# A change to a kernel

A Trainium2 kernel in raw Bass. Each change is traced through the code before it is run; then its result is given, and at the end why.

## The inputs

The reference program's inputs, by name, type and shape:

~~~text
L0_attn_x: float32 [4, 256, 256]
L0_attn_Wq: float32 [256, 256]
L0_attn_Wkv_down: float32 [64, 256]
L0_attn_Wk_up: float32 [256, 64]
L0_attn_Wv_up: float32 [256, 64]
L0_attn_Wo: float32 [256, 256]
L0_ffn_w_fc: float32 [1024, 256]
L0_ffn_w_proj: float32 [256, 1024]
~~~

## The kernel

This version passes the check below. Parts that the changes do not touch are left out, as marked.

~~~python
import concourse.bass as bass
from concourse import mybir
from contextlib import ExitStack
B, T, C, L, H, F = 4, 256, 256, 64, 16, 1024
HD = C // H
P = 128
WINDOW, SINK = 64, 4
TT_ = T // P
CC = C // P
FC = F // P
G = 4
NT = H // G
BLK = 64
VW = HD + 1
QB = 128.0
LN_EPS, FFN_EPS = 1e-5, 1e-6
BIAS_ROWS = BLK + 2 * H + SINK
# ... lines 18 to 21 left out
def layer_kernel(nc, x, wq, wkv, wku, wvu, wo, wfc, wproj, c_idf, c_idh, c_idb, c_mask0, c_mask1,
# ... lines 23 to 27 left out
    AX = mybir.AxisListType
    ctx = ExitStack()
    with ctx:
        def sb(name, shape, dt):
            return ctx.enter_context(nc.sbuf_tensor(name, shape, dt))
        def sem(name):
            return ctx.enter_context(nc.semaphore(name))
        idf = sb("idf", [P, P], fp32)
# ... lines 36 to 40 left out
        bias = sb("bias", [BIAS_ROWS, 2 * H + 1, P], bf16)
# ... lines 42 to 46 left out
        neghalf = sb("neghalf", [P, 5], fp32)
# ... lines 48 to 55 left out
        wkvT = sb("wkvT", [P, 2, CC, L], fp16)
# ... lines 57 to 70 left out
        sq = sb("sq", [P, 5], fp32)
        rsq = sb("rsq", [P, 5], fp32)
        root = sb("root", [P, 5], fp32)
        sc = sb("sc", [P, 5], fp32)
        rr = sb("rr", [P, 2], fp32)
        un = sb("un", [P, 2], fp32)
        xin = sb("xin", [P, TT_, C], fp32)
        st1 = sb("st1", [P, TT_, 6], fp32)
        mv1 = sb("mv1", [P, TT_, 2], fp32)
        ve1 = sb("ve1", [P, TT_], fp32)
        rs1 = sb("rs1", [P, TT_], fp32)
        xn = sb("xn", [P, TT_, C], fp32)
        st2 = sb("st2", [P, TT_, 6], fp32)
        mv2 = sb("mv2", [P, TT_, 2], fp32)
        ve2 = sb("ve2", [P, TT_], fp32)
        rs2 = sb("rs2", [P, TT_], fp32)
        cx = sb("cx", [P, TT_, C], fp32)
        gx = sb("gx", [P, TT_], fp32)
        gxr = sb("gxr", [P, TT_], fp32)
        ga1 = sb("ga1", [P, TT_], fp32)
        a1 = sb("a1", [P, TT_], fp32)
        txs = sb("txs", [P, TT_, C], fp32)
        xhT = sb("xhT", [P, CC, T], fp16)
        xlT = sb("xlT", [P, CC, T], fp16)
        thT = sb("thT", [P, CC, T], fp16)
        tlT = sb("tlT", [P, CC, T], fp16)
# ... lines 97 to 115 left out
        E32 = sb("E32", [P, 2, 2, 2 * T], fp32)
        EH = sb("EH", [P, G, NT, T], fp16)
        EL = sb("EL", [P, G, NT, T], fp16)
        ES32 = sb("ES32", [H * SINK, T], fp32)
        ESH = sb("ESH", [H * SINK, T], fp16)
        ESL = sb("ESL", [H * SINK, T], fp16)
        rden = sb("rden", [P, TT_, H], fp32)
# ... lines 123 to 128 left out
        gl = sb("gl", [P, TT_, F], fp32)
# ... lines 130 to 133 left out
        nmh = sb("nmh", [P, TT_], fp32)
        ch = sb("ch", [P, TT_, F], fp32)
# ... lines 136 to 142 left out
        ring = [ctx.enter_context(nc.psum_tensor(f"ring{i}", [P, 2, 512], fp32)) for i in range(3)]
        aux = ctx.enter_context(nc.psum_tensor("aux", [P, 512], fp32))
        acc = ctx.enter_context(nc.psum_tensor("acc", [P, 512], fp32))
# ... lines 146 to 152 left out
        ld_x = stage("ld_x", 16); ld_res = stage("ld_res", 16); st_out = primed_stage("st_out", 16)
# ... lines 154 to 159 left out
        pool_pro = sem("pool_pro")
        tr_x = stage("tr_x", 1); mm_lat = stage("mm_lat", 1); mm_q = stage("mm_q", 1)
        mm_k = stage("mm_k", 1); mm_v = stage("mm_v", 1); mm_vs = stage("mm_vs", 1)
        xh_ok = stage("xh_ok", 1); xl_ok = stage("xl_ok", 1); th_ok = stage("th_ok", 1); tl_ok = stage("tl_ok", 1)
# ... lines 164 to 166 left out
        var1 = stage("var1", TT_); rstd1 = stage("rstd1", 1); xn_ok = stage("xn_ok", TT_)
        gx_ok = stage("gx_ok", TT_); tx_ok = stage("tx_ok", TT_); a1_ok = stage("a1_ok", 1)
        pool_f = stage("pool_f", 4)
        s1 = stage("s1", 6); s1s = stage("s1s", 1); red1 = primed_stage("red1", 6); red1s = stage("red1s", 1)
        m_ok = stage("m_ok", 2); mT = primed_stage("mT", 1); mT_ok = stage("mT_ok", 1)
        s2 = stage("s2", 4); s2s = primed_stage("s2s", 1); ex = primed_stage("ex", 4); exh = stage("exh", 4); el_ok = primed_stage("el_ok", 4); exs = stage("exs", 2); els = stage("els", 1)
        pv = primed_stage("pv", TT_); y_ok = stage("y_ok", TT_); tr_y = primed_stage("tr_y", 1)
# ... lines 174 to 178 left out
        DF, DB = 9, 11
        dve_f = stage("dve_f", DF); dve_b = stage("dve_b", DB)
        def wait(eng, st, b, k=None):
            s, per, start = st
            v = b * per + (per if k is None else k) + start
            if not isinstance(v, int) or v > start:
                eng.wait_ge(s, v)
        def wait_before(eng, st, b):
            wait(eng, st, b, 0)
        def wait_apart(eng, st, b, k=None):
            wait(eng, st, b, k)
            if not isinstance(b, int):
                eng.sem_inc(passed, 1)
        x_v = x.rearrange("b (i p) c -> b p i c", p=P)
        out_v = out.rearrange("b (i p) c -> b p i c", p=P)
# ... lines 194 to 201 stand in the diff
        NU = len(USES)
        assert NU % 3 == 0
        AT = {(n, i): u for u, (n, i, _) in enumerate(USES)}
        def take(eng, name, i, b, back, front):
            u = AT[(name, i)]
            v, cur = u, True
            while True:
# ... lines 209 to 221 left out
                for st, k in USES[v][2]:
                    if cur:
                        wait(eng, st, b + 1 if is_front else b, k)
                    elif is_front:
                        wait(eng, st, b, k)
                    else:
                        wait_before(eng, st, b)
# ... lines 229 to 238 stand in the diff
            sp.dma_start(idf[:], c_idf).then_inc(ld_id, 16)
            sp.dma_start(xin[:], x_v[0]).then_inc(ld_x[0], 16)
            sp.dma_start(wfc_r[:], wfc.rearrange("(c p) k -> p c k", p=P)).then_inc(ld_wf, 16)
            sp.dma_start(wpr_r[:], wproj.rearrange("(c p) k -> p c k", p=P)).then_inc(ld_wp, 16)
            for dst, src in ((rowlo, c_rowlo), (gmask, c_gmask), (vsmask, c_vsmask), (idh, c_idh), (VSH, c_vsones),
                             (idb, c_idb), (mask0, c_mask0), (mask1, c_mask1), (msink, c_msink), (mov, c_mov),
# ... lines 245 to 254 stand in the diff
                    wait(sp, o_ok, b)
                    sp.dma_start(out_v[b], ob[:]).then_inc(st_out[0], 16)
            schedule(sp, body)
            wait(sp, st_out, B - 1)
        @block.gpsimd
        def _(pool):
            for n, (dst, v) in enumerate(((neghalf, -0.5), (wsq, 0.0), (ones, 1.0), (BDH, 0.0), (BDL, 0.0),
                                          (VH, 1.0), (VL, 0.0), (VSL, 0.0))):
                nc.gpsimd.memset(dst[:], v).then_inc(memsets, 1)
# ... lines 264 to 273 stand in the diff
                wait(pool, exh, b, r + 1)
                if r == 0:
                    wait_before(pool, pv, b)
# ... lines 277 to 310 stand in the diff
                        wait(pool, pool_b, b, 3 * i + 1)
                        nc.gpsimd.tensor_tensor(rsh[:, i:i + 1], veh[:, i:i + 1], neghalf[:, 0:1], ALU.pow).then_inc(pool_b[0], 1)
                        wait(pool, pool_b, b, 3 * i + 2)
                        nc.gpsimd.tensor_tensor(ga2[:, i:i + 1], rsh[:, i:i + 1], gh[:, i:i + 1], ALU.mult).then_inc(pool_b[0], 1)
                        if i == 0:
# ... lines 316 to 321 stand in the diff
            for n, (dst, src) in enumerate(((wq_r[:], wq.rearrange("(c p) k -> p c k", p=P)), (wkv_r[:], wkv),
                                            (wku_r[:], wku.rearrange("(c p) k -> p c k", p=P)),
                                            (wvu_r[:], wvu.rearrange("(c p) k -> p c k", p=P)),
                                            (wo_r[:], wo.rearrange("(c p) k -> p c k", p=P)))):
                act.dma_start(dst, src).then_inc(ld_w[n], 16)
            for n, w in enumerate((wq_r, wkv_r, wku_r, wvu_r, wo_r)):
# ... lines 328 to 330 left out
                rows = w.shape[0]
# ... lines 332 to 335 left out
            for c in range(CC):
                nc.scalar.activation(wqT[:, 0, c, :, :, :], ring[0][:, c, 0:C].rearrange("p (h e) -> p h e", h=H).unsqueeze(2).to_broadcast([P, H, 2, HD]),
                                     ACT.Copy, scale=sc[:, 0:1]).then_inc(w_ev, 1)
            act.wait_ge(w_tr, 2)
            nc.scalar.activation(wkvT[:, 0], ring[1][:, 0, 0:CC * L].rearrange("p (c l) -> p c l", c=CC), ACT.Copy, scale=sc[:, 1:2]).then_inc(w_ev, 1)
            nc.scalar.activation(wkT[:, 0], ring[1][0:L, 1, 0:C].rearrange("p (h e) -> p h e", h=H).unsqueeze(2).to_broadcast([L, H, 2, HD]),
                                 ACT.Copy, scale=sc[0:L, 2:3]).then_inc(w_ev, 1)
# ... lines 343 to 350 stand in the diff
                        if i == 0:
                            wait(act, a1_ok, b)
# ... lines 353 to 377 stand in the diff
                    if back:
                        wait(act, mm_q, b)
                    nc.scalar.activation(xhT[:], src[:, 0, :].rearrange("p (c t) -> p c t", c=CC), ACT.Copy).then_inc(xh_ok[0], 1)
                    if back:
                        wait(act, fc, b)
# ... lines 383 to 394 stand in the diff
                    nc.scalar.activation(qh[:], ring[AT[("f_q", 0)] % 3][:].rearrange("p a n -> p (a n)"), ACT.Copy).then_inc(qh_ok[0], 1)
                    wait(act, mm_k, f)
                    if back:
                        wait(act, s2s, b)
                    nc.scalar.activation(KH[:].rearrange("p t n -> p (t n)"), ring[AT[("f_k", 0)] % 3][:].rearrange("p a n -> p (a n)"),
                                         ACT.Copy, scale=KV_SCALE).then_inc(kh_ok[0], 1)
# ... lines 401 to 405 left out
                    slot = ring[AT[("f_v", 0)] % 3]
# ... lines 407 to 431 left out
        def _(dve):
# ... lines 433 to 440 left out
            def scale_factors():
                dve.wait_ge(w_sqtot, 1)
                nc.vector.tensor_scalar(sq[:], acc[:, 0:10].rearrange("p (a c) -> p a c", a=5)[:, :, 0], LEAST, None, ALU.max).then_inc(bounds, 1)
                dve.wait_ge(roots, 1)
                nc.vector.tensor_scalar(sc[:], rsq[:], NORM, None, ALU.mult).then_inc(scales, 1)
                did_pro(nc.vector.tensor_scalar(rr[:, 0:1], root[:, 0:1], root[:, 2:3], 1.0 / (NORM ** 2 * HD ** 0.5), ALU.mult, ALU.mult))
                did_pro(nc.vector.tensor_scalar(rr[:, 1:2], root[:, 4:5], root[:, 3:4], NORM ** -2, ALU.mult, ALU.mult))
                settle_pro()
                nc.vector.tensor_scalar(un[:], rr[:], root[:, 1:2], 1.0 / (NORM * KV_SCALE), ALU.mult, ALU.mult).then_inc(undo, 1)
            def weight_low_halves():
                def low(ev, k, lo, src, hi):
                    dve.wait_ge(w_ev, ev)
                    nc.vector.scalar_tensor_tensor(out=lo, in0=src, scalar=sc[0:src.shape[0], k:k + 1], in1=hi,
                                                   op0=ALU.mult, op1=ALU.subtract).then_inc(w_lo, 1)
                for c in range(CC):
                    for d in range(2):
                        low(1 + c, 0, wqT[:, 1, c, :, d, :], ring[0][:, c, 0:C].rearrange("p (h e) -> p h e", h=H), wqT[:, 0, c, :, d, :])
                low(3, 1, wkvT[:, 1], ring[1][:, 0, 0:CC * L].rearrange("p (c l) -> p c l", c=CC), wkvT[:, 0])
                for d in range(2):
                    low(5, 2, wkT[:, 1, :, d, :], ring[1][0:L, 1, 0:C].rearrange("p (h e) -> p h e", h=H), wkT[:, 0, :, d, :])
                low(5, 3, wvT[:, 1], ring[1][0:L, 1, C:2 * C], wvT[:, 0])
                low(6, 4, woT[:, 1], ring[2][:, :, 0:C], woT[:, 0])
            def weight_sums():
                dve.wait_ge(ld_wf, 16)
                nc.vector.tensor_reduce(out=wsum[:, 0, :], in_=wfc_r[:], axis=AX.X, op=ALU.add,
                                        apply_absolute_value=True).then_inc(w_abs, 1)
# ... lines 467 to 476 left out
            def ternary(n):
# ... lines 478 to 480 left out
                nc.vector.scalar_tensor_tensor(out=tern[:, n], in0=w, scalar=thr[:, n:n + 1], in1=neg_t[:, n],
                                               op0=ALU.is_gt, op1=ALU.subtract).then_inc(w_tern, 1)
            def second_transposed():
# ... lines 484 to 497 stand in the diff
                        src = ring[AT[("p1", r)] % 3]
                        if r < 2:
                            nc.vector.tensor_reduce(out=mx[:, 0, 8 * r:8 * r + 8], in_=src[:].rearrange("p a (t k) -> p (a t) k", t=NT),
                                                    axis=AX.X, op=ALU.max).then_inc(red1[0], 1)
                        else:
                            gp, tp = divmod(r - 2, 2)
                            o = mx[:, 1, :].rearrange("p (g t) -> p g t", g=G)[:, 2 * gp:2 * gp + 2, 2 * tp:2 * tp + 2]
                            nc.vector.tensor_reduce(out=o, in_=src[:, :, 0:2 * (T - BLK)].rearrange("p a (t k) -> p a t k", t=2),
                                                    axis=AX.X, op=ALU.max).then_inc(red1[0], 1)
                    wait(dve, s1s, b)
                    nc.vector.tensor_reduce(out=flat(smx), in_=aux[:, 0:TT_ * H * SINK].rearrange("p (h s) -> p h s", s=SINK),
                                            axis=AX.X, op=ALU.max).then_inc(red1s[0], 1)
                    wait(dve, red1, b)
                    wait(dve, red1s, b)
                    did(nc.vector.tensor_tensor(flat(mm), flat(mx), flat(smx), ALU.max), "b")
                    settle("b")
                    wait_before(dve, mT, b)
                    nc.vector.tensor_scalar(mhl[:, :, 0, :], mm[:], -1.0, None, ALU.mult).then_inc(m_ok[0], 1)
                    wait(dve, m_ok, b, 1)
                    nc.vector.scalar_tensor_tensor(out=mhl[:, :, 1, :], in0=mm[:], scalar=-1.0, in1=mhl[:, :, 0, :],
                                                   op0=ALU.mult, op1=ALU.subtract).then_inc(m_ok[0], 1)
# ... lines 519 to 563 stand in the diff
                        for j in range(2):
                            did(nc.vector.bn_stats(sth[:, i, j, :], gl[:, i, 512 * j:512 * j + 512]), "b")
                        settle("b", wait_apart)
# ... lines 567 to 572 stand in the diff
                            wait_before(dve, a2_ok, b)
                        nc.vector.tensor_reduce(out=gh[:, i:i + 1], in_=ch[:, i, :], axis=AX.X, op=ALU.max,
                                                apply_absolute_value=True).then_inc(gh_ok[0], 1)
                        wait(dve, gh_ok, b, i + 1)
                        did(nc.vector.reciprocal(ghr[:, i:i + 1], gh[:, i:i + 1]), "b")
# ... lines 578 to 603 stand in the diff
                        ternary(0)
                    wait(dve, qh_ok, f)
# ... lines 606 to 608 left out
                    nc.vector.scalar_tensor_tensor(out=flat(Q), in0=qh[:], scalar=rowlo[:, 0:1],
                                                   in1=ring[AT[("f_q", 0)] % 3][:].rearrange("p a n -> p (a n)"),
                                                   op0=ALU.mult, op1=ALU.add).then_inc(q_ok[0], 1)
                    wait(dve, kh_ok, f)
                    nc.vector.scalar_tensor_tensor(out=flat(KL), in0=ring[AT[("f_k", 0)] % 3][:].rearrange("p a n -> p (a n)"), scalar=KV_SCALE,
                                                   in1=flat(KH), op0=ALU.mult, op1=ALU.subtract).then_inc(kl_ok[0], 1)
                    wait(dve, kl_ok, f)
                    for d, s in ((BDH, KH), (BDL, KL)):
                        o = flat(d).rearrange("p (t n) -> p t n", t=NT)
# ... lines 618 to 623 stand in the diff
                                                   op0=ALU.mult, op1=ALU.subtract).then_inc(v_ok[0], 1)
                    wait(dve, mm_vs, f)
                    nc.vector.scalar_tensor_tensor(out=vs32[:], in0=aux[0:H * SINK, 0:C].rearrange("p (h d) -> p h d", h=H), scalar=KV_SCALE,
                                                   in1=vsmask[:].unsqueeze(2).to_broadcast([H * SINK, H, HD]), op0=ALU.mult, op1=ALU.mult).then_inc(vs_ok[0], 1)
                    wait(dve, vs_ok, f, 1)
                    nc.vector.tensor_copy(VSH[:, :, 0:HD], vs32[:]).then_inc(vs_ok[0], 1)
                    wait(dve, vs_ok, f, 2)
                    nc.vector.tensor_tensor(VSL[:, :, 0:HD], vs32[:], VSH[:, :, 0:HD], ALU.subtract).then_inc(vs_ok[0], 1)
# ... lines 632 to 637 stand in the diff
                        nc.vector.tensor_tensor(t2l[:, i].rearrange("p k n -> p (k n)"), ring[AT[("t2T", i)] % 3][:].rearrange("p a n -> p (a n)"),
                                                t2h[:, i].rearrange("p k n -> p (k n)"), ALU.subtract).then_inc(t2l_ok[0], 1)
                    wait(dve, yh_ok, b)
                    wait_before(dve, mm_wo, b)
                    nc.vector.tensor_tensor(ylT[:], aux[:].rearrange("p (c t) -> p c t", c=CC), yhT[:], ALU.subtract).then_inc(yl_ok[0], 1)
                    wait(dve, mm_wo, b)
                    wait(dve, ld_res, b)
                    for i in range(TT_):
                        nc.vector.scalar_tensor_tensor(out=xat[:, i, :], in0=aux[:, i * C:(i + 1) * C], scalar=un[:, 1:2],
                                                       in1=xres[:, i, :], op0=ALU.mult, op1=ALU.add).then_inc(xa_ok[0], 1)
                    wait(dve, xa_ok, b)
                    wait_before(dve, st_out, b)
                    for i in range(TT_):
                        wait(dve, pr, b, i + 1)
# ... lines 652 to 658 stand in the diff
        def _(pe):
            def flat(t):
# ... lines 661 to 682 left out
            N_EV, N_LO = 6, 9
            HALVES = ((0, 0), (0, 1), (1, 0))
            def weight_totals():
                pe.wait_ge(w_abs, 1 + FC)
                pe.wait_ge(bounds, 1)
                nc.tensor.matmul(acc[:, 0:2 * FC], ones[:], flat(wsum), start=True, stop=True).then_inc(w_tot, 1)
            def weights():
# ... lines 690 to 700 left out
                for j, slot in enumerate((acc, aux)):
                    for k in range(4):
                        for c in range(CC):
                            last = nc.tensor.transpose(slot[:].bitcast(fp16)[:, k * C + c * P:k * C + (c + 1) * P],
                                                       tern[:, 1, c * F + (4 * j + k) * P:c * F + (4 * j + k + 1) * P], idh[:])
# ... lines 706 to 712 stand in the diff
                def fc_tile(i):
                    if i == 0:
                        wait(pe, th_ok, b); wait(pe, tl_ok, b)
                    s = slot("fc", i)
                    for n in range(2):
                        for m, (c, src) in enumerate([(c, src) for src in (thT, tlT) for c in range(CC)]):
# ... lines 719 to 724 stand in the diff
                        s = slot("p1", r)
                        q0, k0, heads, mask = (0, 0, range(NT), mask0) if r < 2 else (P, BLK, range(2 * (r % 2), 2 * (r % 2) + 2), mask1)
                        n, gp = mask.shape[1], (r if r < 2 else (r - 2) // 2)
                        for a in range(2):
                            nc.tensor.matmul(s[:, a, 0:n * len(heads)].rearrange("p (t k) -> p t k", t=len(heads)), idb[:],
                                             mask[:].unsqueeze(1).to_broadcast([P, len(heads), n]), start=True, stop=False, skip_group_check=True)
# ... lines 731 to 752 left out
                    for r in range(4):
                        gp, tp = divmod(r, 2)
# ... lines 755 to 762 left out
                        for j in range(2):
                            t = 2 * tp + j
                            for q0, n, k0 in ((0, P, 0), (P, BLK, BLK), (P + BLK, BLK, P)):
                                for K in (KH, KL):
                                    for a in range(2):
                                        g = 32 * (2 * gp + a)
# ... lines 769 to 793 stand in the diff
                        for n, (x_half, w_half) in enumerate(HALVES):
                            for c in range(CC):
                                last = nc.tensor.matmul(s[:, t // 2, (t % 2) * T:(t % 2 + 1) * T],
                                                        wqT[:, w_half, c, G * t:G * t + G].rearrange("p h d e -> p (h d e)"), (xhT, xlT)[x_half][:, c, :],
                                                        start=(n == 0 and c == 0), stop=(n == 2 and c == CC - 1), skip_group_check=True)
# ... lines 799 to 816 stand in the diff
                    wait(pe, els, b)
# ... lines 818 to 825 stand in the diff
                                             start=(n == 0), stop=False, skip_group_check=True)
                        for h in range(H):
                            t, g = divmod(h, G)
                            parts = ((0, P, 0, 0),) if i == 0 else ((0, BLK, P, 1), (BLK, BLK, P + BLK, 2))
                            for p0, m, q0, v in parts:
                                for e, w in ((EH, VH), (EH, VL), (EL, VH)):
# ... lines 832 to 840 left out
                if front:
# ... lines 842 to 853 left out
                    for j in range(3):
                        for n, (l_half, w_half) in enumerate(HALVES):
                            last = nc.tensor.matmul(s[:, j // 2, (j % 2) * C:(j % 2 + 1) * C], (latH, latL)[l_half][:, BLK * j:BLK * j + P],
                                                    wvT[:, w_half], start=(n == 0), stop=(n == 2), skip_group_check=True)
                    last.then_inc(mm_v[0], 1)
                    for n, (l_half, w_half) in enumerate(HALVES):
# ... lines 860 to 866 stand in the diff
                        wait(pe, t2, b, i + 1)
                        s = slot("t2T", i)
                        for k in range(FC):
                            last = nc.tensor.transpose(s[:, k // 4, (k % 4) * P:(k % 4 + 1) * P], t2s[:, i, k * P:(k + 1) * P], idf[:])
                        last.then_inc(tr_h[0], 1)
                    wait(pe, y_ok, b)
# ... lines 873 to 895 left out
def shape_constants():
# ... lines 897 to 910 left out
    bias = np.zeros((BIAS_ROWS, 2 * H + 1, P), np.float32)
# ... lines 912 to 950 left out
~~~

## The check

Each version is built for the chip and then run in the instruction-level simulator with its race detector on. The run must end, and the outputs must be finite and agree with the reference within bounds. A version can fail by a data race, a semaphore race, a deadlock, NaN or inf, wrong values, a read of memory that it has not written, or a refusal by the build. The simulator fills memory that was never written with NaN and refuses most reads of bytes that still belong to an earlier tile.

## Change 1, to the kernel above

~~~diff
--- before.py
+++ after.py
@@ -194,8 +194,10 @@
         USES = (
             [("p1", r, [(red1, r + 1)]) for r in range(6)]
             + [("fc", i, [(gelu, i + 1)]) for i in range(TT_)]
-            + [("p2", r, [(exh, r + 1)]) for r in range(4)]
-            + [("f_tr", 0, [(xl_ok, 1), (tl_ok, 1)]), ("f_q", 0, [(q_ok, 1)]),
+            + [("p2", r, [(exh, r + 1)]) for r in range(2)]
+            + [("f_tr", 0, [(xl_ok, 1), (tl_ok, 1)])]
+            + [("p2", r, [(exh, r + 1)]) for r in range(2, 4)]
+            + [("f_q", 0, [(q_ok, 1)]),
                ("f_k", 0, [(kl_ok, 1)]), ("f_v", 0, [(v_ok, 1)])]
             + [("t2T", i, [(t2l_ok, i + 1)]) for i in range(TT_)]
         )
@@ -229,10 +231,12 @@
                 break
             return ring[u % 3]
         def schedule(eng, body):
-            body(-1, False, True)
-            with eng.Fori(0, B - 1) as b:
-                body(b, True, True)
-            body(B - 1, True, False)
+            body(-2, False, False, True)
+            body(-1, False, True, True)
+            with eng.Fori(0, B - 3) as b:
+                body(b, True, True, True)
+            body(B - 2, True, True, False)
+            body(B - 1, True, False, False)
         block = ctx.enter_context(nc.Block())
         @block.sync
         def _(sp):
@@ -245,10 +249,10 @@
                              (bias, c_bias)):
                 view = dst[:].bitcast(mybir.dt.uint16) if dst.dtype == bf16 else dst[:]
                 sp.dma_start(view, src).then_inc(ld_const, 16)
-            def body(b, back, front):
-                if front and back:
-                    wait(sp, xn_ok, b)
-                    sp.dma_start(xin[:], x_v[b + 1]).then_inc(ld_x[0], 16)
+            def body(b, back, front, rows):
+                if front and rows:
+                    wait(sp, xn_ok, b + 1)
+                    sp.dma_start(xin[:], x_v[b + 2]).then_inc(ld_x[0], 16)
                 if back:
                     wait_before(sp, xa_ok, b)
                     sp.dma_start(xres[:], x_v[b]).then_inc(ld_res[0], 16)
@@ -264,10 +268,11 @@
             pool.wait_ge(memsets, N_SET)
             for s in primed:
                 pool.sem_inc(s, 1)
-            pool.wait_ge(bounds, 1)
-            nc.gpsimd.tensor_tensor(rsq[:], sq[:], neghalf[:], ALU.pow).then_inc(pool_pro, 1)
-            pool.wait_ge(pool_pro, 1)
-            nc.gpsimd.tensor_tensor(root[:], sq[:], rsq[:], ALU.mult).then_inc(roots, 1)
+            def norms():
+                pool.wait_ge(bounds, 1)
+                nc.gpsimd.tensor_tensor(rsq[:], sq[:], neghalf[:], ALU.pow).then_inc(pool_pro, 1)
+                pool.wait_ge(pool_pro, 1)
+                nc.gpsimd.tensor_tensor(root[:], sq[:], rsq[:], ALU.mult).then_inc(roots, 1)
             def low_half(b, r):
                 gp, tp = divmod(r, 2)
                 wait(pool, ex, b, r + 1)
@@ -277,34 +282,20 @@
                 at = (slice(None), slice(2 * gp, 2 * gp + 2), slice(2 * tp, 2 * tp + 2))
                 nc.gpsimd.tensor_tensor(EL[at].rearrange("p g t q -> p g (t q)"), E32[:, r % 2],
                                         EH[at].rearrange("p g t q -> p g (t q)"), ALU.subtract).then_inc(el_ok[0], 1)
-            def body(b, back, front):
+            def body(b, back, front, rows):
+                if back:
+                    for r in range(4):
+                        low_half(b, r)
+                    wait(pool, exs, b)
+                    nc.gpsimd.tensor_tensor(ESL[:], ES32[:], ESH[:], ALU.subtract).then_inc(els[0], 1)
                 if front:
-                    f = b + 1
-                    wait_apart(pool, var1, f)
-                    nc.gpsimd.tensor_scalar(ve1[:], mv1[:, :, 1], LN_EPS, None, ALU.add).then_inc(pool_f[0], 1)
-                    wait(pool, pool_f, f, 1)
-                    nc.gpsimd.tensor_tensor(rs1[:], ve1[:], neghalf[:, 0:TT_], ALU.pow).then_inc(rstd1[0], 1)
-                if back:
-                    low_half(b, 0)
-                    low_half(b, 1)
-                if front:
-                    wait_apart(pool, gx_ok, f)
-                    nc.gpsimd.tensor_scalar(ve2[:], mv2[:, :, 1], FFN_EPS, None, ALU.add).then_inc(pool_f[0], 1)
-                    wait(pool, pool_f, f, 2)
-                    nc.gpsimd.tensor_tensor(rs2[:], ve2[:], neghalf[:, 0:TT_], ALU.pow).then_inc(pool_f[0], 1)
-                    wait(pool, pool_f, f, 3)
-                    nc.gpsimd.tensor_tensor(ga1[:], rs2[:], gx[:], ALU.mult).then_inc(pool_f[0], 1)
                     if back:
                         wait(pool, gelu, b)
                     else:
                         pool.wait_ge(means, 1)
-                    wait_apart(pool, pool_f, f, 4)
+                    wait_apart(pool, pool_f, b + 1, 4)
                     nc.gpsimd.tensor_scalar(a1[:], ga1[:], gam128[:, 0:1], None, ALU.mult).then_inc(a1_ok[0], 1)
                 if back:
-                    low_half(b, 2)
-                    low_half(b, 3)
-                    wait(pool, exs, b)
-                    nc.gpsimd.tensor_tensor(ESL[:], ES32[:], ESH[:], ALU.subtract).then_inc(els[0], 1)
                     for i in range(TT_):
                         wait_apart(pool, gh_ok, b, i + 1)
                         nc.gpsimd.tensor_scalar(veh[:, i:i + 1], mvh[:, i, 1:2], FFN_EPS, None, ALU.add).then_inc(pool_b[0], 1)
@@ -316,6 +307,22 @@
                             wait_before(pool, o_ok, b)
                         wait_apart(pool, pool_b, b, 3 * i + 3)
                         nc.gpsimd.tensor_scalar(a2[:, i:i + 1], ga2[:, i:i + 1], gam128[:, 1:2], None, ALU.mult).then_inc(a2_ok[0], 1)
+                if rows:
+                    n = b + 2
+                    wait_apart(pool, var1, n)
+                    nc.gpsimd.tensor_scalar(ve1[:], mv1[:, :, 1], LN_EPS, None, ALU.add).then_inc(pool_f[0], 1)
+                    wait(pool, pool_f, n, 1)
+                    nc.gpsimd.tensor_tensor(rs1[:], ve1[:], neghalf[:, 0:TT_], ALU.pow).then_inc(rstd1[0], 1)
+                    wait_apart(pool, gx_ok, n)
+                    nc.gpsimd.tensor_scalar(ve2[:], mv2[:, :, 1], FFN_EPS, None, ALU.add).then_inc(pool_f[0], 1)
+                    wait(pool, pool_f, n, 2)
+                    nc.gpsimd.tensor_tensor(rs2[:], ve2[:], neghalf[:, 0:TT_], ALU.pow).then_inc(pool_f[0], 1)
+                    wait(pool, pool_f, n, 3)
+                    if front:
+                        wait(pool, a1_ok, n - 1)
+                    nc.gpsimd.tensor_tensor(ga1[:], rs2[:], gx[:], ALU.mult).then_inc(pool_f[0], 1)
+                if not (back or front):
+                    norms()
             schedule(pool, body)
         @block.scalar
         def _(act):
@@ -343,8 +350,20 @@
             nc.scalar.activation(wvT[:, 0], ring[1][0:L, 1, C:2 * C], ACT.Copy, scale=sc[0:L, 3:4]).then_inc(w_ev, 1)
             act.wait_ge(w_tr, 3)
             nc.scalar.activation(woT[:, 0], ring[2][:, :, 0:C], ACT.Copy, scale=sc[:, 4:5]).then_inc(w_ev, 1)
-            def body(b, back, front):
+            def body(b, back, front, rows):
                 f = b + 1
+                def exponentials(r):
+                    gp, tp = divmod(r, 2)
+                    at = (slice(None), slice(2 * gp, 2 * gp + 2), slice(2 * tp, 2 * tp + 2))
+                    src = ring[AT[("p2", r)] % 3]
+                    wait(act, s2, b, r + 1)
+                    if r < 2:
+                        wait_before(act, pv, b)
+                        wait_before(act, el_ok, b)
+                    else:
+                        wait(act, el_ok, b, r - 1)
+                    nc.scalar.activation(E32[:, r % 2], src[:], ACT.Exp, scale=un[:, 0:1]).then_inc(ex[0], 1)
+                    nc.scalar.activation(EH[at].rearrange("p g t q -> p g (t q)"), src[:], ACT.Exp, scale=un[:, 0:1]).then_inc(exh[0], 1)
                 if back:
                     for i in range(TT_):
                         wait(act, fc, b, i + 1)
@@ -353,25 +372,8 @@
                             wait_before(act, t2, b)
                         nc.scalar.activation(gl[:, i, :], ring[AT[("fc", i)] % 3][:].rearrange("p a n -> p (a n)"),
                                              ACT.Gelu, scale=a1[:, i:i + 1]).then_inc(gelu[0], 1)
-                    for r in range(4):
-                        gp, tp = divmod(r, 2)
-                        wait(act, s2, b, r + 1)
-                        if r == 0:
-                            wait_before(act, pv, b)
-                        at = (slice(None), slice(2 * gp, 2 * gp + 2), slice(2 * tp, 2 * tp + 2))
-                        src = ring[AT[("p2", r)] % 3]
-                        if r < 2:
-                            wait_before(act, el_ok, b)
-                        else:
-                            wait(act, el_ok, b, r - 1)
-                        nc.scalar.activation(E32[:, r % 2], src[:], ACT.Exp, scale=un[:, 0:1]).then_inc(ex[0], 1)
-                        nc.scalar.activation(EH[at].rearrange("p g t q -> p g (t q)"), src[:], ACT.Exp, scale=un[:, 0:1]).then_inc(exh[0], 1)
-                    wait(act, s2s, b)
-                    for e in (ES32, ESH):
-                        nc.scalar.activation(e[:], aux[0:H * SINK, 0:T], ACT.Exp, scale=un[0:H * SINK, 0:1]).then_inc(exs[0], 1)
-                    for i in range(TT_):
-                        wait(act, nm_ok, b, i + 1)
-                        nc.scalar.activation(ch[:, i, :], gl[:, i, :], ACT.Identity, bias=nmh[:, i:i + 1]).then_inc(ch_ok[0], 1)
+                    exponentials(0)
+                    exponentials(1)
                 if front:
                     wait(act, tr_x, f)
                     src = ring[AT[("f_tr", 0)] % 3]
@@ -383,12 +385,24 @@
                     nc.scalar.activation(thT[:], src[:, 1, :].rearrange("p (c t) -> p c t", c=CC), ACT.Copy).then_inc(th_ok[0], 1)
                     if not back:
                         weights()
+                if back:
+                    for i in range(TT_):
+                        wait(act, nm_ok, b, i + 1)
+                        nc.scalar.activation(ch[:, i, :], gl[:, i, :], ACT.Identity, bias=nmh[:, i:i + 1]).then_inc(ch_ok[0], 1)
+                    exponentials(2)
+                if front:
                     wait(act, mm_lat, f)
                     if back:
                         wait(act, mm_vs, b)
                     nc.scalar.activation(latH[:], aux[0:L, 0:T], ACT.Copy).then_inc(lath_ok[0], 1)
                     nc.scalar.activation(latSH[:], aux[0:L, 0:SINK].unsqueeze(1).to_broadcast([L, H, SINK]),
                                          ACT.Copy).then_inc(lath_ok[0], 1)
+                if back:
+                    exponentials(3)
+                    wait(act, s2s, b)
+                    for e in (ES32, ESH):
+                        nc.scalar.activation(e[:], aux[0:H * SINK, 0:T], ACT.Exp, scale=un[0:H * SINK, 0:1]).then_inc(exs[0], 1)
+                if front:
                     wait(act, mm_q, f)
                     if back:
                         wait(act, q_ok, b)
@@ -484,14 +498,51 @@
                 for j, slot in enumerate((acc, aux)):
                     dve.wait_ge(w_tr, 6 + j)
                     nc.vector.tensor_copy(prT[:, 4 * j:4 * j + 4, :], slot[:].bitcast(fp16).rearrange("p (k c) -> p k c", k=4)).then_inc(w_ev, 1)
-            def body(b, back, front):
+            def body(b, back, front, rows):
                 f = b + 1
                 steps = {"f": 0, "b": 0}
                 def did(ins, w):
                     steps[w] += 1
                     ins.then_inc((dve_f if w == "f" else dve_b)[0], 1)
                 def settle(w, how=wait):
-                    how(dve, dve_f if w == "f" else dve_b, f if w == "f" else b, steps[w])
+                    how(dve, dve_f if w == "f" else dve_b, b + 2 if w == "f" else b, steps[w])
+                n = b + 2
+                def row_stats():
+                    wait(dve, ld_x, n)
+                    for i in range(TT_):
+                        did(nc.vector.bn_stats(st1[:, i, :], xin[:, i, :]), "f")
+                    settle("f", wait_apart)
+                    for i in range(TT_):
+                        nc.vector.bn_aggr(mv1[:, i, :], st1[:, i, :]).then_inc(var1[0], 1)
+                def row_norm():
+                    wait(dve, rstd1, n)
+                    wait(dve, var1, n)
+                    if front:
+                        wait(dve, tr_x, b + 1)
+                    for i in range(TT_):
+                        nc.vector.tensor_scalar(xn[:, i, :], xin[:, i, :], mv1[:, i, 0:1], rs1[:, i:i + 1],
+                                                ALU.subtract, ALU.mult).then_inc(xn_ok[0], 1)
+                    wait(dve, xn_ok, n)
+                    for i in range(TT_):
+                        did(nc.vector.bn_stats(st2[:, i, :], xn[:, i, :]), "f")
+                    settle("f", wait_apart)
+                    for i in range(TT_):
+                        did(nc.vector.bn_aggr(mv2[:, i, :], st2[:, i, :]), "f")
+                    settle("f")
+                def row_scale():
+                    for i in range(TT_):
+                        did(nc.vector.tensor_scalar(cx[:, i, :], xn[:, i, :], mv2[:, i, 0:1], None, ALU.subtract), "f")
+                    settle("f")
+                    if front:
+                        wait(dve, pool_f, b + 1)
+                    for i in range(TT_):
+                        nc.vector.tensor_reduce(out=gx[:, i:i + 1], in_=cx[:, i, :], axis=AX.X, op=ALU.max,
+                                                apply_absolute_value=True).then_inc(gx_ok[0], 1)
+                    wait(dve, gx_ok, n)
+                    did(nc.vector.reciprocal(gxr[:], gx[:]), "f")
+                    settle("f")
+                    for i in range(TT_):
+                        nc.vector.tensor_scalar(txs[:, i, :], cx[:, i, :], gxr[:, i:i + 1], QB, ALU.mult, ALU.mult).then_inc(tx_ok[0], 1)
                 if back:
                     for r in range(6):
                         wait(dve, s1, b, r + 1)
@@ -519,45 +570,13 @@
                     wait(dve, mT, b)
                     wait_before(dve, s2s, b)
                     nc.vector.tensor_copy(mov[BLK:BLK + 2 * H, :], aux[BLK:BLK + 2 * H, 0:T // 2].bitcast(bf16)).then_inc(mT_ok[0], 1)
-                if front:
-                    if not back:
-                        scale_factors()
-                    wait(dve, ld_x, f)
-                    for i in range(TT_):
-                        did(nc.vector.bn_stats(st1[:, i, :], xin[:, i, :]), "f")
-                    settle("f", wait_apart)
-                    for i in range(TT_):
-                        nc.vector.bn_aggr(mv1[:, i, :], st1[:, i, :]).then_inc(var1[0], 1)
-                    wait(dve, rstd1, f)
-                    wait(dve, var1, f)
-                    if back:
-                        wait(dve, tr_x, b)
-                    for i in range(TT_):
-                        nc.vector.tensor_scalar(xn[:, i, :], xin[:, i, :], mv1[:, i, 0:1], rs1[:, i:i + 1],
-                                                ALU.subtract, ALU.mult).then_inc(xn_ok[0], 1)
-                    wait(dve, xn_ok, f)
-                    for i in range(TT_):
-                        did(nc.vector.bn_stats(st2[:, i, :], xn[:, i, :]), "f")
-                    settle("f", wait_apart)
-                    for i in range(TT_):
-                        did(nc.vector.bn_aggr(mv2[:, i, :], st2[:, i, :]), "f")
-                    settle("f")
-                    for i in range(TT_):
-                        did(nc.vector.tensor_scalar(cx[:, i, :], xn[:, i, :], mv2[:, i, 0:1], None, ALU.subtract), "f")
-                    settle("f")
-                    if back:
-                        wait(dve, a1_ok, b)
-                    for i in range(TT_):
-                        nc.vector.tensor_reduce(out=gx[:, i:i + 1], in_=cx[:, i, :], axis=AX.X, op=ALU.max,
-                                                apply_absolute_value=True).then_inc(gx_ok[0], 1)
-                    wait(dve, gx_ok, f)
-                    did(nc.vector.reciprocal(gxr[:], gx[:]), "f")
-                    settle("f")
-                    for i in range(TT_):
-                        nc.vector.tensor_scalar(txs[:, i, :], cx[:, i, :], gxr[:, i:i + 1], QB, ALU.mult, ALU.mult).then_inc(tx_ok[0], 1)
-                    if not back:
-                        weight_low_halves()
-                        weight_sums()
+                if not back and not front:
+                    row_stats()
+                    row_norm()
+                    row_scale()
+                    scale_factors()
+                    weight_low_halves()
+                    weight_sums()
                 if back:
                     for i in range(TT_):
                         wait(dve, gelu, b, i + 1)
@@ -567,6 +586,14 @@
                         did(nc.vector.bn_aggr(mvh[:, i, :], flat(sth[:, i])), "b")
                         settle("b")
                         nc.vector.tensor_scalar(nmh[:, i:i + 1], mvh[:, i, 0:1], -1.0, None, ALU.mult).then_inc(nm_ok[0], 1)
+                if front:
+                    wait(dve, tr_x, f)
+                    src = ring[AT[("f_tr", 0)] % 3]
+                    wait(dve, xh_ok, f)
+                    nc.vector.tensor_tensor(xlT[:], src[:, 0, :].rearrange("p (c t) -> p c t", c=CC), xhT[:], ALU.subtract).then_inc(xl_ok[0], 1)
+                    wait(dve, th_ok, f)
+                    nc.vector.tensor_tensor(tlT[:], src[:, 1, :].rearrange("p (c t) -> p c t", c=CC), thT[:], ALU.subtract).then_inc(tl_ok[0], 1)
+                if back:
                     for i in range(TT_):
                         wait(dve, ch_ok, b, i + 1)
                         if i == 0:
@@ -578,26 +605,10 @@
                         settle("b")
                         nc.vector.tensor_scalar(t2s[:, i, :], ch[:, i, :], ghr[:, i:i + 1], QB, ALU.mult, ALU.mult).then_inc(t2[0], 1)
                 if front:
-                    wait(dve, tr_x, f)
-                    src = ring[AT[("f_tr", 0)] % 3]
-                    wait(dve, xh_ok, f)
-                    nc.vector.tensor_tensor(xlT[:], src[:, 0, :].rearrange("p (c t) -> p c t", c=CC), xhT[:], ALU.subtract).then_inc(xl_ok[0], 1)
-                    wait(dve, th_ok, f)
-                    nc.vector.tensor_tensor(tlT[:], src[:, 1, :].rearrange("p (c t) -> p c t", c=CC), thT[:], ALU.subtract).then_inc(tl_ok[0], 1)
                     wait(dve, mm_lat, f)
                     wait(dve, lath_ok, f)
                     nc.vector.tensor_tensor(latL[:], aux[0:L, 0:T], latH[:], ALU.subtract).then_inc(latl_ok[0], 1)
                     nc.vector.tensor_tensor(latSL[:], aux[0:L, 0:SINK].unsqueeze(1).to_broadcast([L, H, SINK]), latSH[:], ALU.subtract).then_inc(latl_ok[0], 1)
-                if back:
-                    for i in range(TT_):
-                        wait(dve, pv, b, i + 1)
-                        o = (acc if i == 0 else aux)[:, 0:H * VW].rearrange("p (h d) -> p h d", h=H)
-                        did(nc.vector.reciprocal(rden[:, i, :], o[:, :, HD]), "b")
-                        settle("b")
-                        if i == 0:
-                            wait_before(dve, tr_y, b)
-                        nc.vector.tensor_tensor(y[:, i, :].rearrange("p (h d) -> p h d", h=H), o[:, :, 0:HD],
-                                                rden[:, i, :].unsqueeze(2).to_broadcast([P, H, HD]), ALU.mult).then_inc(y_ok[0], 1)
                 if front:
                     if not back:
                         weights()
@@ -618,6 +629,21 @@
                         o = bass.AP(o.tensor, o.offset, [o.ap[0], [P + SINK, NT], [NT * SINK, G], [1, SINK]])
                         nc.vector.tensor_tensor(o, s[:, :, 0:SINK].unsqueeze(2).to_broadcast([P, NT, G, SINK]),
                                                 gmask[:].unsqueeze(1).unsqueeze(3).to_broadcast([P, NT, G, SINK]), ALU.mult).then_inc(bd_ok[0], 1)
+                if rows and back:
+                    row_stats()
+                if back:
+                    for i in range(TT_):
+                        wait(dve, pv, b, i + 1)
+                        o = (acc if i == 0 else aux)[:, 0:H * VW].rearrange("p (h d) -> p h d", h=H)
+                        did(nc.vector.reciprocal(rden[:, i, :], o[:, :, HD]), "b")
+                        settle("b")
+                        if i == 0:
+                            wait_before(dve, tr_y, b)
+                        nc.vector.tensor_tensor(y[:, i, :].rearrange("p (h d) -> p h d", h=H), o[:, :, 0:HD],
+                                                rden[:, i, :].unsqueeze(2).to_broadcast([P, H, HD]), ALU.mult).then_inc(y_ok[0], 1)
+                if rows and back:
+                    row_norm()
+                if front:
                     wait(dve, vh_ok, f)
                     nc.vector.scalar_tensor_tensor(out=VL[:, :, :, 0:HD], in0=ring[AT[("f_v", 0)] % 3][:].rearrange("p a n -> p (a n)")[:, 0:3 * C]
                                                    .rearrange("p (j h d) -> p j h d", j=3, h=H), scalar=KV_SCALE, in1=VH[:, :, :, 0:HD],
@@ -632,6 +658,11 @@
                     if not back:
                         ternary(1)
                         second_transposed()
+                        row_stats()
+                        row_norm()
+                        row_scale()
+                if rows and back:
+                    row_scale()
                 if back:
                     for i in range(TT_):
                         wait(dve, t2h_ok, b, i + 1)
@@ -652,7 +683,7 @@
                         wait(dve, a2_ok, b, i + 1)
                         nc.vector.scalar_tensor_tensor(out=ob[:, i, :], in0=acc[:, i * C:(i + 1) * C], scalar=a2[:, i:i + 1],
                                                        in1=xat[:, i, :], op0=ALU.mult, op1=ALU.add).then_inc(o_ok[0], 1)
-                assert not front or steps["f"] == DF, steps
+                assert not rows or steps["f"] == DF, steps
                 assert not back or steps["b"] == DB, steps
             schedule(dve, body)
         @block.tensor
@@ -706,7 +737,7 @@
                     last.then_inc(w_tr, 1)
                 pe.wait_ge(w_ev, N_EV + 4)
                 pe.wait_ge(ld_const, N_CONST)
-            def body(b, back, front):
+            def body(b, back, front, rows):
                 f = b + 1
                 def slot(name, i=0):
                     return take(pe, name, i, b, back, front)
@@ -719,6 +750,31 @@
                             last = nc.tensor.matmul(s[:, n, :], src[:, c, i * P:(i + 1) * P], fcT[:, c, 512 * n:512 * n + 512],
                                                     start=(m == 0), stop=(m == 2 * CC - 1))
                     last.then_inc(fc[0], 1)
+                def transposed_rows():
+                    s = slot("f_tr")
+                    if not back:
+                        pe.wait_ge(w_lo, N_LO)
+                    wait(pe, xn_ok, f)
+                    for c in range(CC):
+                        for i in range(TT_):
+                            nc.tensor.transpose(s[:, 0, c * T + i * P:c * T + (i + 1) * P], xn[:, i, c * P:(c + 1) * P], idf[:])
+                    wait(pe, tx_ok, f)
+                    for c in range(CC):
+                        for i in range(TT_):
+                            last = nc.tensor.transpose(s[:, 1, c * T + i * P:c * T + (i + 1) * P], txs[:, i, c * P:(c + 1) * P], idf[:])
+                    last.then_inc(tr_x[0], 1)
+                def latents():
+                    wait(pe, xh_ok, f)
+                    wait(pe, xl_ok, f)
+                    if back:
+                        wait(pe, mT_ok, b)
+                    for n, (x_half, w_half) in enumerate(HALVES):
+                        for c in range(CC):
+                            last = nc.tensor.matmul(aux[0:L, 0:T], wkvT[:, w_half, c, :], (xhT, xlT)[x_half][:, c, :],
+                                                    start=(n == 0 and c == 0), stop=(n == 2 and c == CC - 1))
+                    last.then_inc(mm_lat[0], 1)
+                    if not back:
+                        weight_totals()
                 if back:
                     wait(pe, q_ok, b); wait(pe, kh_ok, b)
                     for r in range(6):
@@ -769,25 +825,18 @@
                                         last = nc.tensor.matmul(s[:, a, T * j + q0:T * j + q0 + n], K[g:g + 32, t, k0:k0 + P],
                                                                 Q[g:g + 32, t, q0:q0 + n], start=False, stop=True, skip_group_check=True)
                         last.then_inc(s2[0], 1)
+                        if front and r == 1:
+                            transposed_rows()
+                        if front and r == 2:
+                            latents()
+                    if front:
+                        wait(pe, latl_ok, f)
                     nc.tensor.matmul(aux[:, 0:T], bias[:, 2 * H, :], mov[:], start=True, stop=False, skip_group_check=True)
                     for t in range(NT):
                         for K in (BDH, BDL):
                             last = nc.tensor.matmul(aux[:, 0:T], K[:, t, :], Q[:, t, :], start=False,
                                                     stop=(t == NT - 1 and K is BDL), skip_group_check=True)
                     last.then_inc(s2s[0], 1)
-                if front:
-                    s = slot("f_tr")
-                    if not back:
-                        pe.wait_ge(w_lo, N_LO)
-                    wait(pe, xn_ok, f)
-                    for c in range(CC):
-                        for i in range(TT_):
-                            nc.tensor.transpose(s[:, 0, c * T + i * P:c * T + (i + 1) * P], xn[:, i, c * P:(c + 1) * P], idf[:])
-                    wait(pe, tx_ok, f)
-                    for c in range(CC):
-                        for i in range(TT_):
-                            last = nc.tensor.transpose(s[:, 1, c * T + i * P:c * T + (i + 1) * P], txs[:, i, c * P:(c + 1) * P], idf[:])
-                    last.then_inc(tr_x[0], 1)
                 def q_products():
                     s = slot("f_q")
                     for t in range(NT):
@@ -799,18 +848,9 @@
                                 if (t, n, c) != (NT - 1, 2, CC - 1):
                                     yield
                     last.then_inc(mm_q[0], 1)
-                if front:
-                    wait(pe, xh_ok, f)
-                    wait(pe, xl_ok, f)
-                    if back:
-                        wait(pe, exs, b)
-                    for n, (x_half, w_half) in enumerate(HALVES):
-                        for c in range(CC):
-                            last = nc.tensor.matmul(aux[0:L, 0:T], wkvT[:, w_half, c, :], (xhT, xlT)[x_half][:, c, :],
-                                                    start=(n == 0 and c == 0), stop=(n == 2 and c == CC - 1))
-                    last.then_inc(mm_lat[0], 1)
-                    if not back:
-                        weight_totals()
+                if front and not back:
+                    transposed_rows()
+                    latents()
                 q_steps = q_products() if front else iter(())
                 if back:
                     wait(pe, exs, b)
@@ -818,8 +858,6 @@
                     wait(pe, exh, b)
                     wait(pe, el_ok, b)
                     wait_before(pe, o_ok, b)
-                    if front:
-                        wait(pe, latl_ok, f)
                     for i, o in ((0, acc), (1, aux)):
                         for n, (e, v) in enumerate(((ESH, VSH), (ESH, VSL), (ESL, VSH))):
                             nc.tensor.matmul(o[:, 0:H * VW], e[:, i * P:(i + 1) * P], v[:].rearrange("p h d -> p (h d)"),
@@ -860,7 +898,7 @@
                         last = nc.tensor.matmul(aux[0:H * SINK, 0:C], (latSH, latSL)[l_half][:].rearrange("p h s -> p (h s)"), wvT[:, w_half],
                                                 start=(n == 0), stop=(n == 2))
                     last.then_inc(mm_vs[0], 1)
-                if not back:
+                if front and not back:
                     weights()
                 if back:
                     for i in range(TT_):
~~~

### Trace

1. Hunks in order.
 - `USES`: `f_tr` moves between the `p2` pairs; ring slots.
 - `schedule`: five calls with a new `rows` flag and a shorter `Fori`.
 - SP: `xin` loads batch b+2 under `xn_ok` of b+1.
 - Pool: prologue powers become `norms()`; the row part (`var1`, `rstd1`, `pool_f`, `gx_ok`) goes to the end for n = b+2.
 - ACT: `exponentials(r)` split around `xhT`/`thT`, `ch`, `latH`.
 - DVE: row work split into `row_stats`, `row_norm`, `row_scale`; `y` and `xlT`/`tlT` moved.
 - PE: `transposed_rows` after `p2` 1, `latents` after `p2` 2, `latl_ok` wait before the sink product; `weights()` guarded by front.

2. Ring. `p1` is u 0-5, `fc` 6-7, `p2` 0-1 at 8-9, `f_tr` 10, `p2` 2-3 at 11-12, `f_q` 13, `f_k` 14, `f_v` 15, `t2T` 16-17. That is 18, so `assert NU % 3 == 0` holds. `f_tr` lands in slot 1 after `fc` 1 (`gelu` 2); `p2` 2 in slot 2 after `p2` 0 (`exh` 1); `p2` 3 in slot 0 after `p2` 1 (`exh` 2); `f_q` in slot 1 after `f_tr` (`xl_ok`, `tl_ok`). PE issues in the same order. Part of `take` is left out; the printed release waits fit this order.

3. `schedule`. The old version ran `body(-1)`, `Fori(0, B - 1)`, `body(B - 1)`. With B = 4 the batches 0, 1, 2 must come from `Fori(0, 3)`, so the end is exclusive: an inclusive end would make batch 3 run twice and load `x_v[4]`. The new one runs `body(-2)`, `body(-1)`, `Fori(0, B - 3)` = `Fori(0, 1)`, `body(2)`, `body(3)`. The loop yields b = 0 only. Is b = 1 covered elsewhere? The two calls after the loop are `B - 2` = 2 and `B - 1` = 3. Nothing calls body(1).

4. What the missing trip leaves undone. `rows` bodies are b = -2, -1, 0, giving n = 0, 1, 2; `x_v[3]` is never loaded. Fronts run for f = 0 (b = -1), 1 (b = 0), then 3 (b = 2). Batch 2's front never runs.
 PE in `body(2)` opens its back with `wait(pe, q_ok, b)`. `q_ok` is `stage(..., 1)` style, one increment in each front on DVE by the printed `flat(Q)` instruction. The wait wants 2·1 + 1 = 3 above its start value, which every wait shares. Increments so far: f = 0 and f = 1, two. The third would come from DVE in `body(2)`.

5. Can DVE reach that third increment first? DVE in `body(2)` opens its back with `wait(dve, s1, b, r + 1)`: `s1` has 6 per batch, so it wants 13. PE has given 6 (b = 0 only), and PE stands at `q_ok`. DVE stands at `s1`, so each waits on the other.
 SP agrees: `wait_before(sp, xa_ok, 2)` expects two finished batches of `xa_ok` while only batch 0 has one. ACT waits on `fc` for batch 2, which PE never issues. The cycle does not depend on timing.

6. Does anything earlier stop the run? Pool first. `a1` in `body(-1)` waits `pool_f` 4 of batch 0, given by the row part of `body(-2)`; in `body(0)` it waits for batch 1, given in `body(-1)`. `ga1` is overwritten only after `wait(pool, a1_ok, n - 1)`. DVE overwrites `gx` after `wait(dve, pool_f, b + 1)`, and Pool's last read of it is inside those four steps. `mv2` is overwritten after `rstd1` of n, an instruction Pool issues after a wait on `pool_f` that follows its older `mv2` read. Closed.

7. Prologue. DVE in `body(-2)` does the rows of batch 0 and then `scale_factors()`; Pool does its rows and then `norms()`, the same order, so `bounds` and `roots` meet. `weight_sums` precedes PE's `weight_totals` in `body(-1)`. `neghalf` is behind `pool.wait_ge(memsets, N_SET)`. SP in `body(-1)` waits `xn_ok` of batch 0 and loads `x_v[1]`. No stall here.

8. `aux` in `body(0)`. `latents` writes it after `mT_ok`, the increment on DVE's `mov` copy, its previous reader. `s2s` writes it after `latl_ok`; DVE waits `lath_ok` before those reads, so ACT's reads are finished too. `pv` follows `exs`. `xn` and `txs` are rewritten after `tr_x` of b+1. No race appears on these lines; the later `mm_vs` waits sit in lines left out.

9. Cross-engine order in `body(0)`. ACT: exponentials 0 and 1, `tr_x`, `xhT`/`thT`, `ch`, exponential 2, `latH`, exponential 3. PE: `p2` 0-1, `transposed_rows`, `p2` 2, `latents`, `p2` 3. DVE: `nm`, `xlT`/`tlT`, `gh`/`t2s`, `latL`. Each wait finds its producer earlier. `E32[:, r % 2]` for r = 2 and 3 waits `el_ok` 1 and 2. `dve_f` counts 2+2+2+2+1 = 9 = `DF`, so that assert holds.

10. Weighing. The moved waits traced above hold in the bodies that run. The loop count is certain: with B = 4, batch 1's body is skipped, and `body(2)` leaves PE at `q_ok` and DVE at `s1` on every schedule. A race before that point would have to come from the lines left out. The forecast is that the run stops making progress on entering `body(2)`.

Verdict before the run: it deadlocks (chance of passing: 3 in 100).

### Result

The version deadlocked.

~~~text
DeadlockException: Deadlock detected!
simulate(): machine quiescent with 12 timeline(s) still parked — deadlock:
  Core 0: DVE waits for PE, PE waits for DVE.
  The program has branches, so an instruction said to be still to come may never run.
  Core 0: DVE is stuck at I-736 (TensorReduce, kernel.py:551): s1 (Sem156) is 6 and must be >= 13. PE I-1609 (Matmult, kernel.py:790) would add 1, but comes 10 instructions after I-1599, where PE is stuck; 11 more instructions would add to it.
  Core 0: PE is stuck at I-1599 (EventSemaphore, just before kernel.py:785): q_ok (Sem142) is 2 and must be >= 3. DVE I-797 (TensorScalarPtr, kernel.py:620) would add 1, but comes 35 instructions after I-736, where DVE is stuck.
  Core 0: SP is stuck at I-82 (DMACopy, kernel.py:258): xa_ok (Sem188) is 3 and must be >= 5. DVE I-829 (TensorScalarPtr, kernel.py:677) would add 1, but comes 53 instructions after I-736, where DVE is stuck; 3 more i
~~~

## Trying a fix

Steps 3 to 5 found this: `Fori(0, B - 3)` omits batch 1. The message agrees: DVE sees `s1` at 6, needing 13; PE sees `q_ok` at 2, needing 3. The exclusive end must be `B - 2`, because the calls after the loop start there.

~~~diff
--- before.py
+++ after.py
@@ -234,5 +234,5 @@
             body(-2, False, False, True)
             body(-1, False, True, True)
-            with eng.Fori(0, B - 3) as b:
+            with eng.Fori(0, B - 2) as b:
                 body(b, True, True, True)
             body(B - 2, True, True, False)
~~~

The loop now yields 0 and 1, so fronts cover batches 0 to 3 and backs 0 to 3. Row parts reach n = 3, and `x_v[b + 2]` ends at `x_v[3]`. Body 0 already ran without a reported race. The new risk is the second trip: reuse of `xn`, `aux` and `ga1` between trips. The printed waits cover those, but some left-out waits cannot be checked, so a pass is likely. Chance of passing: 88 in 100.

The patched version passed the check.

The pass confirms that the missing body was the fault, and shows no second one behind it in the simulator; the patched version was not run on a chip. The patch cures the fault: body(1) runs again, and no wait is added or loosened. It gives up nothing of the change, since the rows two batches ahead and the split exponentials stay. The other moved waits passed together; no run tested a hunk alone. The printed waits did not cover `aux` in full, as the try said: the instructions that give `s1s` and `mT`, and any wait directly before them, stand in lines left out, so those were not traced in full.

## Why change 1 failed

The rule comes from the code: each value that `wait` asks for is `b * per` plus a count and a start, so every batch index below b must have run. The old `Fori(0, B - 1)` followed by `body(B - 1)` left no gap. A chip would hang too: the Trainium skill's page on debugging hangs lists an unsatisfiable set of semaphore waits as a usual cause (not run).

The trace in hindsight. The forecast was right. Step 3 decided it by enumerating the bodies, and steps 4 and 5, which hold, gave the exact wait values that the message prints for `q_ok` and `s1`. Step 2's ring releases rest partly on left-out lines of `take`. Step 8 is wrong that the later `mm_vs` waits are left out: `wait(dve, mm_vs, f)` and `wait(act, mm_vs, b)` are printed, and what is not printed is any wait by PE before the products that give `mm_vs`. The patched version's pass reports no fault there in the simulator, and says nothing of a chip.

To carry over. When a software pipeline gains a stage and its loop is split into more peeled calls, list every body index that runs, with the real batch count, and check that none is skipped or repeated before tracing any semaphore.
